# A change to a kernel

A Trainium2 kernel in raw Bass. Each change is traced through the code before it is run; then its result is given, and at the end why.

## The inputs

From the reference program:

~~~python
kernel_name = 'mk_xattn_ffn_d1_seqx_r4_78f309'
~~~

The reference program's inputs, by name, type and shape:

~~~text
x: float32 [8, 256, 256]
ctx_1024: float32 [8, 256, 256]
L0_xattn_Wq: float32 [256, 256]
L0_xattn_bq: float32 [256]
L0_xattn_Wk: float32 [256, 256]
L0_xattn_bk: float32 [256]
L0_xattn_Wv: float32 [256, 256]
L0_xattn_bv: float32 [256]
L0_xattn_Wo: float32 [256, 256]
L0_xattn_bo: float32 [256]
L0_ffn_moe_router: float32 [256, 8]
L0_ffn_moe_w13: float32 [8, 256, 1024]
L0_ffn_moe_w2: float32 [8, 512, 256]
~~~

## The kernel

This version passes the check below. Parts that the changes do not touch are left out, as marked.

~~~python
from contextlib import ExitStack
import concourse.bass as bass
from concourse import mybir
F32 = mybir.dt.float32
F32R = mybir.dt.float32r
BF16 = mybir.dt.bfloat16
I32 = mybir.dt.int32
U32 = mybir.dt.uint32
ALU = mybir.AluOpType
ACT = mybir.ActivationFunctionType
AX_X = mybir.AxisListType.X
P = 128
EPS = 1e-5
TOP = 2
def at_least(engine, semaphore, count):
    if not (isinstance(count, int) and count <= 0):
        engine.wait_ge(semaphore, count)
def own(engine, semaphore):
    engine.wait_ge(semaphore, 1)
def xattn_moe(nc, x, ctx_in, wq, bq, wk, bk, wv, bv, wo, bo, router, w13, w2, out):
    B, S, D = x.shape
    NE, _, F2 = w13.shape
    F = F2 // 2
    T = B * S
    KD = D // P
    KF = F // P
    NS = S // P
    NBLK = (TOP * T + NE * (P - 1)) // P
    NMETA = NBLK + 1
    ROWS = NE * T
    SCALE = float(D) ** -0.5
    assert KD == 2 and NS == 2 and S == 256 and F == 512 and out.shape[0] == T + P
    xn_dram = nc.dram_tensor("xn_dram", (T + P, D), F32).ap()
    table = nc.dram_tensor("token_table", (ROWS + P, 2), I32).ap()
    with ExitStack() as ctx:
        def sb(name, shape, dt=F32):
            return ctx.enter_context(nc.sbuf_tensor(name, shape, dt))
        def bank(name):
            return ctx.enter_context(nc.psum_tensor(name, [P, 512], F32))
        def sem(name):
            return ctx.enter_context(nc.semaphore(name))
        w13_hi = sb("w13_hi", [P, NE * KD * F2], F32R)
        w13_lo = sb("w13_lo", [P, NE * KD * F2], F32R)
        w13_raw = sb("w13_raw", [P, F2])
# ... lines 45 to 47 left out
        before = sb("before", [P, P], BF16)
        ones_b = sb("ones_b", [P, P], BF16)
        expert_no = sb("expert_no", [P, NS, TOP, NE])
        expert_row = sb("expert_row", [P, NS, NE])
# ... lines 52 to 54 left out
        bT = sb("bT", [P, KD, D])
# ... lines 56 to 64 left out
        c_val = sb("c_val", [P, NS, D])
        xn = sb("xn", [P, NS, D])
        xnT = sb("xnT", [P, KD, S])
        cT = sb("cT", [P, KD, S])
        qT = sb("qT", [P, KD, S])
        probs = sb("probs", [P, NS, S])
        pT = sb("pT", [P, NS, S])
        zT = sb("zT", [P, KD, S])
        x1 = sb("x1", [P, NS, D])
# ... lines 74 to 76 left out
        spare = x_res[:, 1, :].bitcast(I32).rearrange("p (c w) -> p c w", w=2)
        wq_sb, wk_sb, wv_sb, wo_sb, woT = probs, pT, zT, x1, xn2
        bq_wide, bv_wide = (x2T[:, n, :].rearrange("p (k c) -> p k c", k=KD) for n in range(2))
        st = sb("st", [P, 2, NS, 6])
# ... lines 81 to 91 left out
        top_i = sb("top_i", [P, NS, 8], U32)
        top_f = sb("top_f", [P, NS, TOP])
        onehot = sb("onehot", [P, NS, TOP, NE])
        member = sb("member", [P, NS, NE], BF16)
        so_far = sb("so_far", [P, NE], BF16)
        pos = sb("pos", [P, NS, NE])
        picked = sb("picked", [P, NS, TOP, NE])
        slot_f = sb("slot_f", [P, NS, TOP])
        slot = sb("slot", [P, NS, TOP], I32)
        gap = sb("gap", [P, NS])
        egap = sb("egap", [P, NS])
        egap1 = sb("egap1", [P, NS])
        entry = sb("entry", [P, NS, TOP, 2], I32)
        entry_f = entry[:].bitcast(F32)
        cnt = sb("cnt", [P, NE])
        over = xn[:, 0, 0:NE * (T // P)].rearrange("p (e n) -> p e n", e=NE)
# ... lines 108 to 116 left out
        tab_g = sb("tab_g", [P, 2, 2], I32)
        tab_s = sb("tab_s", [P, 2, 2], I32)
        xgT_hi = sb("xgT_hi", [P, KD, P], F32R)
        xgT_lo = sb("xgT_lo", [P, KD, P], F32R)
        xg, y = c_turn, x_ln
        sg, h = (z[:].rearrange("p k d -> p (k d)") for z in (xnT, probs))
        hT = zT[:].rearrange("p k (j c) -> p (k j) c", c=P)
        banks = [bank(f"bank{n}") for n in range(8)]
        X, C, Q, SC, PT, Z, O, M = banks
        G, U, XG, HT, Y = banks[:5]
        s_wq, s_wk, s_wv, s_wo, s_small = (sem(f"s_{n}") for n in ("wq", "wk", "wv", "wo", "small"))
        s_xl, s_xs, s_raw, s_hi, s_lo = (sem(f"s_{n}") for n in ("xl", "xs", "raw", "hi", "lo"))
        s_w2 = sem("s_w2")
        s_zeroed, s_filled = sem("s_zeroed"), sem("s_filled")
        s_const, s_pre, s_wide, s_spare = (sem(f"s_{n}") for n in ("const", "pre", "wide", "spare"))
        s_fold, s_folded = sem("s_fold"), sem("s_folded")
        s_xn, s_xnT, s_XT, s_CT, s_cT, s_cturn, s_cval = (
            sem(f"s_{n}") for n in ("xn", "xnT", "XT", "CT", "cT", "cturn", "cval"))
        s_Q, s_qT, s_QB, s_qbk, s_S, s_max, s_nb, s_exp, s_rinv = (
            sem(f"s_{n}") for n in ("Q", "qT", "QB", "qbk", "S", "max", "nb", "exp", "rinv"))
        s_PT, s_pT, s_Z, s_zT, s_O, s_x1, s_xb = (
            sem(f"s_{n}") for n in ("PT", "pT", "Z", "zT", "O", "x1", "xb"))
        s_st1, s_ve1, s_rs1, s_st2, s_ve2, s_rs2, s_xn2, s_X2, s_x2T = (
            sem(f"s_{n}") for n in ("st1", "ve1", "rs1", "st2", "ve2", "rs2", "xn2", "X2", "x2T"))
        s_bn1, s_bn2 = sem("s_bn1"), sem("s_bn2")
        s_store_x1, s_store_xn = sem("s_store_x1"), sem("s_store_xn")
        s_L, s_log, s_topv, s_topi, s_topf, s_gap, s_egap, s_eg1, s_hot, s_mem, s_acc = (
            sem(f"s_{n}") for n in ("L", "log", "topv", "topi", "topf", "gap", "egap", "eg1", "hot", "mem", "acc"))
        s_POS, s_pos, s_pick, s_slotf, s_slot, s_w0, s_w1, s_tok, s_scat = (
            sem(f"s_{n}") for n in ("POS", "pos", "pick", "slotf", "slot", "w0", "w1", "tok", "scat"))
        s_CNT, s_m, s_meta = sem("s_CNT"), sem("s_m"), sem("s_meta")
        s_tabg = [sem(f"s_tabg{n}") for n in range(2)]
        s_tabs = [sem(f"s_tabs{n}") for n in range(2)]
        s_gath = [sem(f"s_gath{n}") for n in range(2)]
        s_XG, s_xgh, s_xgl, s_G, s_U, s_silu, s_h, s_HT, s_hT, s_Y, s_y, s_add = (
            sem(f"s_{n}") for n in ("XG", "xgh", "xgl", "G", "U", "silu", "h", "HT", "hT", "Y", "y", "add"))
        x_v = x.rearrange("b (s p) d -> b p s d", p=P)
        c_v = ctx_in.rearrange("b (s p) d -> b p s d", p=P)
        w13_v = w13.rearrange("e (k p) f -> (e k) p f", p=P)
        w2_v = w2.rearrange("e (k p) d -> e p k d", p=P)
        rows_v = out[0:T].rearrange("(b s p) d -> b p s d", p=P, s=NS)
        xn_v = xn_dram[0:T].rearrange("(b s p) d -> b p s d", p=P, s=NS)
        def part(i):
            if not isinstance(i, int):
                return True, True, True, True
            return -1 <= i < B - 1, 0 <= i < B, 1 <= i <= B, 2 <= i <= B + 1
        def batches(engine, step):
            for i in range(-1, 3):
                step(i)
            with engine.Fori(3, B - 2) as i:
                step(i)
            for i in range(B - 2, B + 2):
                step(i)
        LAST_SPLIT = B + 1 + 3
        BEHIND = range(LAST_SPLIT + 1, NE * KD)
        def blocks(engine, step):
            for b in range(3):
                step(0, b)
            with engine.Fori(1, (NBLK - 3) // 2) as j:
                step(j, 1)
                step(j, 2)
            for b in range(NBLK - 2, NBLK + 1):
                step(0, b)
        assert NBLK % 2 == 1
        block = ctx.enter_context(nc.Block())
        @block.sync
        def _(sp):
            def kp(w):
                return w.rearrange("(k p) d -> p k d", p=P)
            def norm_operand(b):
                at_least(sp, s_xn, b)
                sp.dma_start(x_ln[:], x_v[b]).then_inc(s_xl, 16)
            def turn_operand(b):
                at_least(sp, s_CT, b)
                sp.dma_start(c_turn[:], c_v[b]).then_inc(s_cturn, 16)
            def raw(n):
                at_least(sp, s_lo, n)
                sp.dma_start(w13_raw[:], w13_v[n]).then_inc(s_raw, 16)
            sp.dma_start(wq_sb[:], kp(wq)).then_inc(s_wq, 16)
            sp.dma_start(wk_sb[:], kp(wk)).then_inc(s_wk, 16)
            norm_operand(0)
            turn_operand(0)
            with nc.allow_non_contiguous_dma("three bias vectors turned into columns"):
                for n, b in enumerate((bq, bk, bv)):
                    sp.dma_start(bias_col[:, n, :], b.rearrange("(k p) -> p k", p=P)).then_inc(s_small, 16)
            sp.dma_start(bo_row[0:1, :], bo.rearrange("(a d) -> a d", a=1)).then_inc(s_small, 16)
            sp.dma_start(wo_sb[:], kp(wo)).then_inc(s_wo, 16)
            sp.dma_start(wv_sb[:], kp(wv)).then_inc(s_wv, 16)
            sp.dma_start(router_sb[:], kp(router)).then_inc(s_small, 16)
            raw(0)
            norm_operand(1)
            sp.wait_ge(s_pre, 1)
# ... lines 209 to 215 left out
            turn_operand(1)
            raw(1)
            raw(2)
            def step(i):
                nxt, cur, prev, prev2 = part(i)
                p = i - 1
                more = not isinstance(i, int) or i < B - 2
                if more and cur:
                    norm_operand(i + 2)
                if cur:
                    at_least(sp, s_Z, i)
                    sp.dma_start(c_val[:], c_v[i]).then_inc(s_cval, 16)
                if more and cur:
                    turn_operand(i + 2)
                if not isinstance(i, int) or i >= 0:
                    raw(i + 3)
                if cur:
                    sp.dma_start(w2_sb[:, bass.ds(i * (KF * D), KF * D)].rearrange("p (k d) -> p k d", k=KF),
                                 w2_v[i]).then_inc(s_w2, 16)
                if prev:
                    sp.wait_ge(s_x1, p + 1)
                    sp.dma_start(rows_v[p], x1[:]).then_inc(s_store_x1, 16)
                if cur:
                    if isinstance(i, int) and i == 0:
                        sp.wait_ge(s_zeroed, 32)
                        sp.wait_ge(s_filled, 32)
                    at_least(sp, s_x1, i)
                    sp.dma_start(x_res[:], x_v[i]).then_inc(s_xs, 16)
                if prev:
                    sp.wait_ge(s_xn2, p + 1)
                    sp.dma_start(xn_v[p], xn2[:]).then_inc(s_store_xn, 16)
            batches(sp, step)
            for n in BEHIND:
                raw(n)
            def first_row(j, c):
                return sp.value_load(meta[0:1, 1, bass.ds(2 * j + c, 1)], min_val=0, max_val=ROWS)
            def rows_gather(j, c):
                r = first_row(j, c)
                sp.dma_start(tab_g[:, c % 2, :], table[bass.ds(r, P), :]).then_inc(s_tabg[c % 2], 16)
            def rows_scatter(j, c):
                r = first_row(j, c)
                sp.dma_start(tab_s[:, c % 2, :], table[bass.ds(r, P), :]).then_inc(s_tabs[c % 2], 16)
            sp.wait_ge(s_meta, 1)
            sp.wait_ge(s_scat, 16 * B * NS * TOP)
            rows_gather(0, 0)
            rows_gather(0, 1)
            def load_rows(j, c):
                b = 2 * j + c
                if not isinstance(b, int) or b + 2 < NBLK:
                    sp.wait_ge(s_gath[c % 2], 16 * (j + c // 2 + 1))
                    rows_gather(j, c + 2)
                if not isinstance(b, int) or b < NBLK:
                    at_least(sp, s_add, 16 * (b - 1))
                    rows_scatter(j, c)
            blocks(sp, load_rows)
            sp.wait_ge(s_add, 16 * NBLK)
            sp.wait_ge(s_store_x1, 16 * B)
            sp.wait_ge(s_zeroed, 32)
        @block.scalar
        def _(act):
            def folded(count, dst, src):
                act.wait_ge(s_fold, count)
                nc.scalar.activation(dst, src, ACT.Copy).then_inc(s_folded, 1)
            def high(n):
                act.wait_ge(s_raw, 16 * (n + 1))
                nc.scalar.activation(w13_hi[:, bass.ds(n * F2, F2)], w13_raw[:], ACT.Copy).then_inc(s_hi, 1)
            high(0)
            folded(1, bT[:].rearrange("p k d -> p (k d)"), Z[:])
            def step(i):
                nxt, cur, prev, prev2 = part(i)
                n, p, pp = i + 1, i - 1, i - 2
                if nxt:
                    act.wait_ge(s_XT, n + 1)
                    nc.scalar.activation(xnT[:].rearrange("p k d -> p (k d)"), X[:], ACT.Copy).then_inc(s_xnT, 1)
                if cur:
                    act.wait_ge(s_nb, i + 1)
                    at_least(act, s_rinv, i)
                    for s in range(NS):
                        nc.scalar.activation(probs[:, s, :], SC[:, s * S:(s + 1) * S], ACT.Exp,
                                             bias=nbias[:, s:s + 1], scale=SCALE,
                                             accum_out=rowsum[:, s:s + 1]).then_inc(s_exp, 1)
                if nxt:
                    act.wait_ge(s_CT, n + 1)
                    nc.scalar.activation(cT[:].rearrange("p k d -> p (k d)"), C[:], ACT.Copy).then_inc(s_cT, 1)
                if isinstance(i, int) and i == 0:
                    high(2)
                if isinstance(i, int) and i == -1:
                    folded(2, small[:], M[:, 0:2 * KD + 1])
                    folded(3, woT[:].rearrange("p k d -> p (k d)"), PT[:])
                    high(1)
                if prev2:
                    act.wait_ge(s_gap, pp + 1)
                    nc.scalar.activation(egap[:], gap[:], ACT.Exp).then_inc(s_egap, 1)
                if cur:
                    act.wait_ge(s_PT, i + 1)
                    at_least(act, s_Z, i)
                    nc.scalar.activation(pT[:].rearrange("p k d -> p (k d)"), PT[:], ACT.Copy).then_inc(s_pT, 1)
                if isinstance(i, int) and i == 0:
                    folded(5, bvo[:], O[:, 0:D])
                if nxt:
                    act.wait_ge(s_Q, n + 1)
                    for m in range(KD):
                        nc.scalar.activation(qT[:, m, :], Q[:, m * S:(m + 1) * S], ACT.Identity,
                                             bias=small[:, m:m + 1]).then_inc(s_qT, 1)
                if isinstance(i, int) and i == -1:
                    folded(4, mvo[:].rearrange("p k d -> p (k d)"), SC[:])
                if not isinstance(i, int) or i >= 0:
                    high(i + 3)
                if cur:
                    act.wait_ge(s_Z, i + 1)
                    nc.scalar.activation(zT[:].rearrange("p k d -> p (k d)"), Z[:], ACT.Copy).then_inc(s_zT, 1)
                if prev:
                    act.wait_ge(s_X2, p + 1)
                    nc.scalar.activation(x2T[:].rearrange("p k d -> p (k d)"), X[:], ACT.Copy).then_inc(s_x2T, 1)
            batches(act, step)
            for n in BEHIND:
                high(n)
            def expert(j, c):
                b = 2 * j + c
                cur = not isinstance(b, int) or b < NBLK
                nxt = not isinstance(b, int) or b + 1 < NBLK
                if cur:
                    act.wait_ge(s_G, b + 1)
                    at_least(act, s_h, b)
                    nc.scalar.activation(sg, G[:], ACT.Silu).then_inc(s_silu, 1)
                if nxt:
                    act.wait_ge(s_XG, b + 2)
                    nc.scalar.activation(xgT_hi[:].rearrange("p k d -> p (k d)"), XG[:, 0:D], ACT.Copy).then_inc(s_xgh, 1)
                if not isinstance(b, int) or b >= 1:
                    act.wait_ge(s_Y, b)
                    act.wait_ge(s_tabs[(c + 1) % 2], 16 * (j + (c - 1) // 2 + 1))
                    at_least(act, s_add, 16 * (b - 2))
                    q = (c + 1) % 2
                    nc.scalar.activation(y[:, q, :], Y[:, 0:D], ACT.Copy,
                                         scale=tab_s[:, q, 1:2].bitcast(F32)).then_inc(s_y, 1)
            act.wait_ge(s_XG, 1)
            nc.scalar.activation(xgT_hi[:].rearrange("p k d -> p (k d)"), XG[:, 0:D], ACT.Copy).then_inc(s_xgh, 1)
            blocks(act, expert)
        @block.gpsimd
        def _(pool):
# ... lines 356 to 365 left out
            kw = dict(channel_multiplier=0, allow_small_or_imprecise_dtypes=True)
            g.iota(expert_no[:], [[0, NS], [0, TOP], [1, NE]], base=0, **kw).then_inc(s_const, 1)
            g.iota(expert_row[:], [[0, NS], [T, NE]], base=0, **kw).then_inc(s_const, 1)
            g.iota(block_edge[:], [[0, NE], [P, T // P]], base=0, **kw).then_inc(s_const, 1)
            g.iota(block_no[:], [[1, NMETA], [0, NE]], base=0, **kw).then_inc(s_const, 1)
            g.iota(entry[:, :, :, 0], [[P, NS], [0, TOP]], base=-S, channel_multiplier=1).then_inc(s_tok, 1)
            def rstd_of(which, s_in, s_eps, s_out, count):
                pool.wait_ge(s_in, count)
                g.tensor_scalar(var_eps[:, which, :], mv[:, which, :, 1], EPS, None, ALU.add).then_inc(s_eps, 1)
                pool.wait_ge(s_eps, count)
                g.tensor_tensor(rstd[:, which, :], var_eps[:, which, :], minus_half[:], ALU.pow).then_inc(s_out, 1)
            pool.wait_ge(s_pre, 2)
            rstd_of(0, s_st1, s_ve1, s_rs1, 1)
            def step(i):
                nxt, cur, prev, prev2 = part(i)
                n, p, pp = i + 1, i - 1, i - 2
                more = not isinstance(i, int) or i < B - 2
                if more:
                    rstd_of(0, s_st1, s_ve1, s_rs1, i + 3)
                if prev:
                    rstd_of(1, s_st2, s_ve2, s_rs2, p + 1)
                if cur:
                    pool.wait_ge(s_xs, 16 * (i + 1))
                    if isinstance(i, int):
                        pool.wait_ge(s_folded, 5)
                    for s in range(NS):
                        g.tensor_tensor(x_res[:, s, :], x_res[:, s, :], bvo[:], ALU.add).then_inc(s_xb, 1)
                if isinstance(i, int) and i == 1:
                    pool.wait_ge(s_filled, 32)
                if prev2:
                    pool.wait_ge(s_tok, 2 * pp + 2)
                    pool.wait_ge(s_slot, pp + 1)
                    pool.wait_ge(s_w1, pp + 1)
                    own(pool, s_const)
                    for s in range(NS):
                        for k in range(TOP):
                            g.indirect_dma_start(
                                out=table[:, :], out_offset=bass.IndirectOffsetOnAxis(ap=slot[:, s, k:k + 1], axis=0),
                                in_=entry[:, s, k, :], in_offset=None).then_inc(s_scat, 16)
            batches(pool, step)
            def gather(j, c):
                q = c % 2
                pool.wait_ge(s_tabg[q], 16 * (j + c // 2 + 1))
                own(pool, s_const)
                g.indirect_dma_start(
                    out=xg[:, q, :], out_offset=None, in_=xn_dram[:, :],
                    in_offset=bass.IndirectOffsetOnAxis(ap=tab_g[:, q, 0:1], axis=0)).then_inc(s_gath[q], 16)
            pool.wait_ge(s_store_xn, 16 * B)
            pool.wait_ge(s_store_x1, 16 * B)
# ... lines 415 to 417 left out
            def expert(j, c):
                b = 2 * j + c
                if not isinstance(b, int) or b + 2 < NBLK:
                    pool.wait_ge(s_XG, b + 1)
                    gather(j, c + 2)
                if not isinstance(b, int) or b >= 1:
                    q = (c + 1) % 2
                    pool.wait_ge(s_y, b)
                    at_least(pool, s_add, 16 * (b - 1))
                    own(pool, s_const)
                    g.indirect_dma_start(
                        out=out[:, :], out_offset=bass.IndirectOffsetOnAxis(ap=tab_s[:, q, 0:1], axis=0),
                        in_=y[:, q, :], in_offset=None, compute_op=ALU.add).then_inc(s_add, 16)
            blocks(pool, expert)
        @block.vector
        def _(dve):
# ... lines 434 to 436 left out
            v.memset(ones_b[:], 1.0).then_inc(s_wide, 1)
            v.memset(so_far[:], 0.0).then_inc(s_acc, 1)
            v.memset(minus_half[:], -0.5).then_inc(s_pre, 1)
            def norm_stats(which, src, s_bn, s_out, count):
                for s in range(NS):
                    v.bn_stats(st[:, which, s, :], src(s)).then_inc(s_bn, 1)
                for s in range(NS):
                    dve.wait_ge(s_bn, NS * (count - 1) + s + 1)
                    own(dve, s_pre)
                    w = v.bn_aggr(mv[:, which, s, :], st[:, which, s, :])
                w.then_inc(s_out, 1)
            def norm_in_stats(b):
                dve.wait_ge(s_xl, 16 * (b + 1))
                at_least(dve, s_xn, b)
                norm_stats(0, lambda s: x_ln[:, s, :], s_bn1, s_st1, b + 1)
            def norm_in(b):
                dve.wait_ge(s_rs1, b + 1)
                at_least(dve, s_XT, b)
                for s in range(NS):
                    w = v.tensor_scalar(xn[:, s, :], x_ln[:, s, :], mv[:, 0, s, 0:1], rstd[:, 0, s:s + 1],
                                        ALU.subtract, ALU.mult)
                w.then_inc(s_xn, 1)
            norm_in_stats(0)
            norm_in(0)
            dve.wait_ge(s_small, 80)
            dve.wait_ge(s_wide, 2)
            for k in range(KD):
                v.tensor_scalar(bq_wide[:, k, :], ones_f[:], bias_col[:, 0, k:k + 1], None, ALU.mult).then_inc(s_wide, 1)
                v.tensor_scalar(bv_wide[:, k, :], ones_f[:], bias_col[:, 2, k:k + 1], None, ALU.mult).then_inc(s_wide, 1)
            def low(n):
                dve.wait_ge(s_hi, n + 1)
                at = bass.ds(n * F2, F2)
                v.tensor_tensor(w13_lo[:, at], w13_raw[:], w13_hi[:, at].bitcast(F32), ALU.subtract).then_inc(s_lo, 1)
            low(0)
            def step(i):
                nxt, cur, prev, prev2 = part(i)
                n, p, pp = i + 1, i - 1, i - 2
                more = not isinstance(i, int) or i < B - 2
                if cur:
                    dve.wait_ge(s_S, i + 1)
                    at_least(dve, s_nb, i)
                    v.tensor_reduce(smax[:], SC[:].rearrange("p (s k) -> p s k", s=NS), AX_X, ALU.max).then_inc(s_max, 1)
                    dve.wait_ge(s_max, 2 * i + 1)
                    dve.wait_ge(s_qbk, i + 1)
                    v.scalar_tensor_tensor(out=full_max[:], in0=smax[:], scalar=SCALE, in1=qbk[:],
                                           op0=ALU.mult, op1=ALU.add).then_inc(s_max, 1)
                    dve.wait_ge(s_max, 2 * i + 2)
                    at_least(dve, s_exp, NS * i)
                    v.tensor_tensor(nbias[:], qbk[:], full_max[:], ALU.subtract).then_inc(s_nb, 1)
                if more:
                    norm_in_stats(i + 2)
                if isinstance(i, int) and i == 0:
                    low(2)
                if prev2:
                    dve.wait_ge(s_L, pp + 1)
                    at_least(dve, s_topi, NS * pp)
# ... lines 493 to 497 left out
                    for s in range(NS):
                        dve.wait_ge(s_topv, NS * pp + s + 1)
                        own(dve, s_pre)
                        v.max_index(top_i[:, s, :], top_v[:, s, :], logits[:, s, :]).then_inc(s_topi, 1)
                    v.tensor_tensor(gap[:], top_v[:, :, 1], top_v[:, :, 0], ALU.subtract).then_inc(s_gap, 1)
                    dve.wait_ge(s_topi, NS * pp + NS)
                    v.tensor_copy(top_f[:], top_i[:, :, 0:TOP]).then_inc(s_topf, 1)
                    dve.wait_ge(s_topf, pp + 1)
                    v.tensor_tensor(onehot[:], expert_no[:], top_f[:].unsqueeze(3).to_broadcast([P, NS, TOP, NE]),
                                    ALU.is_equal).then_inc(s_hot, 1)
                    dve.wait_ge(s_hot, pp + 1)
                    at_least(dve, s_acc, NS * pp + 1)
                    v.tensor_tensor(member[:], onehot[:, :, 0, :], onehot[:, :, 1, :], ALU.add).then_inc(s_mem, 1)
                if prev:
                    dve.wait_ge(s_O, p + 1)
# ... lines 513 to 516 left out
                    for s in range(NS):
                        w = v.scalar_tensor_tensor(out=x1[:, s, :], in0=O[:, s * D:(s + 1) * D], scalar=rinv[:, s:s + 1],
                                                   in1=x_res[:, s, :], op0=ALU.mult, op1=ALU.add)
                    w.then_inc(s_x1, 1)
                if nxt:
                    dve.wait_ge(s_QB, n + 1)
                    dve.wait_ge(s_folded, 2)
                    at_least(dve, s_nb, n)
                    v.tensor_scalar(qbk[:], M[:, 32:32 + NS], small[:, 2 * KD:2 * KD + 1], SCALE,
                                    ALU.add, ALU.mult).then_inc(s_qbk, 1)
                if prev:
                    dve.wait_ge(s_x1, p + 1)
                    norm_stats(1, lambda s: x1[:, s, :], s_bn2, s_st2, p + 1)
                if more:
                    norm_in(i + 2)
                if cur:
                    dve.wait_ge(s_exp, NS * (i + 1))
                    at_least(dve, s_x1, i)
                    v.reciprocal(rinv[:], rowsum[:]).then_inc(s_rinv, 1)
                if prev:
                    dve.wait_ge(s_rs2, p + 1)
                    at_least(dve, s_store_xn, 16 * p)
                    for s in range(NS):
                        w = v.tensor_scalar(xn2[:, s, :], x1[:, s, :], mv[:, 1, s, 0:1], rstd[:, 1, s:s + 1],
                                            ALU.subtract, ALU.mult)
                    w.then_inc(s_xn2, 1)
                if prev2:
                    dve.wait_ge(s_POS, pp + 1)
                    v.tensor_tensor(pos[:].rearrange("p s e -> p (s e)"), M[:, 64:64 + NS * NE],
                                    expert_row[:].rearrange("p s e -> p (s e)"), ALU.add).then_inc(s_pos, 1)
                    dve.wait_ge(s_acc, NS * pp + 1)
                    for s in range(NS):
                        v.tensor_tensor(so_far[:], so_far[:], member[:, s, :], ALU.add).then_inc(s_acc, 1)
                        dve.wait_ge(s_acc, NS * pp + s + 2)
                    dve.wait_ge(s_pos, pp + 1)
                    for k in range(TOP):
                        w = v.tensor_tensor(picked[:, :, k, :], onehot[:, :, k, :], pos[:], ALU.mult)
                    w.then_inc(s_pick, 1)
                    dve.wait_ge(s_egap, pp + 1)
                    v.tensor_scalar(egap1[:], egap[:], 1.0, None, ALU.add).then_inc(s_eg1, 1)
                    dve.wait_ge(s_pick, pp + 1)
                    v.tensor_reduce(slot_f[:], picked[:], AX_X, ALU.add).then_inc(s_slotf, 1)
                    at_least(dve, s_scat, 16 * NS * TOP * pp)
                    dve.wait_ge(s_tok, 2 * pp + 1)
                    v.tensor_scalar(entry[:, :, :, 0], entry[:, :, :, 0], float(S), None, ALU.add).then_inc(s_tok, 2)
                    dve.wait_ge(s_slotf, pp + 1)
                    v.tensor_copy(slot[:], slot_f[:]).then_inc(s_slot, 1)
                    dve.wait_ge(s_eg1, pp + 1)
                    v.reciprocal(entry_f[:, :, 0, 1], egap1[:]).then_inc(s_w0, 1)
                    dve.wait_ge(s_w0, pp + 1)
                    v.tensor_tensor(entry_f[:, :, 1, 1], egap[:], entry_f[:, :, 0, 1], ALU.mult).then_inc(s_w1, 1)
                if isinstance(i, int) and i == -1:
                    low(1)
                if not isinstance(i, int) or i >= 0:
                    low(i + 3)
            batches(dve, step)
            def link(ins, n):
                ins.then_inc(s_m, 1)
                dve.wait_ge(s_m, n)
            dve.wait_ge(s_CNT, 1)
            link(v.tensor_copy(cnt[:], M[:, 0:NE]), 1)
            link(v.tensor_tensor(over, cnt[:].unsqueeze(2).to_broadcast([P, NE, T // P]), block_edge[:], ALU.is_gt), 2)
            link(v.tensor_reduce(nblk[:], over, AX_X, ALU.add), 3)
            link(v.tensor_tensor_scan(ends[:], ones_f[:, 0:NE], nblk[:], 0.0, ALU.mult, ALU.add), 4)
            link(v.tensor_tensor(done, block_no[:], ends[:].unsqueeze(1).to_broadcast([P, NMETA, NE]), ALU.is_ge), 5)
            link(v.tensor_tensor(done_n, done, nblk[:].unsqueeze(1).to_broadcast([P, NMETA, NE]), ALU.mult), 6)
            link(v.tensor_reduce(blk_e[:], done, AX_X, ALU.add), 7)
            link(v.tensor_reduce(blk_s[:], done_n, AX_X, ALU.add), 8)
            link(v.tensor_tensor(blk_j[:], block_no[:, :, 0], blk_s[:], ALU.subtract), 9)
            link(v.tensor_scalar(blk_j[:], blk_j[:], float(P), None, ALU.mult), 10)
            link(v.scalar_tensor_tensor(out=blk_r[:], in0=blk_e[:], scalar=float(T), in1=blk_j[:],
                                        op0=ALU.mult, op1=ALU.add), 11)
            link(v.tensor_scalar(meta[:, 0, :], blk_e[:], float(NE - 1), None, ALU.min), 12)
            v.tensor_scalar(meta[:, 1, :], blk_r[:], float(ROWS), None, ALU.min).then_inc(s_meta, 1)
            for n in BEHIND:
                low(n)
            def tokens_low(b):
                dve.wait_ge(s_xgh, b + 1)
                v.tensor_tensor(xgT_lo[:].rearrange("p k d -> p (k d)"), XG[:, 0:D],
                                xgT_hi[:].rearrange("p k d -> p (k d)").bitcast(F32), ALU.subtract).then_inc(s_xgl, 1)
            tokens_low(0)
            def expert(j, c):
                b = 2 * j + c
                if not isinstance(b, int) or b < NBLK:
                    dve.wait_ge(s_silu, b + 1)
                    dve.wait_ge(s_U, b + 1)
                    at_least(dve, s_HT, b)
                    v.tensor_tensor(h, sg, U[:], ALU.mult).then_inc(s_h, 1)
                    if not isinstance(b, int) or b + 1 < NBLK:
                        tokens_low(b + 1)
                    dve.wait_ge(s_HT, b + 1)
                    v.tensor_copy(zT[:].rearrange("p k d -> p (k d)"), HT[:]).then_inc(s_hT, 1)
            blocks(dve, expert)
        @block.tensor
        def _(pe):
            t = nc.tensor
            def turned(dst, src, cols):
                for s in range(src.shape[1]):
                    for k in range(cols):
                        w = t.transpose(dst[:, k * src.shape[1] * P + s * P:k * src.shape[1] * P + (s + 1) * P],
                                        src[:, s, k * P:(k + 1) * P], ident[:])
                return w
            def fold_biases():
                pe.wait_ge(s_small, 80)
                pe.wait_ge(s_wide, 6)
                for n, wt in ((0, wk_sb), (1, wq_sb)):
                    for m in range(KD):
                        for k in range(KD):
                            t.matmul(M[:, n * KD + m:n * KD + m + 1], wt[:, k, m * P:(m + 1) * P],
                                     bias_col[:, n, k:k + 1], start=(k == 0), stop=(k == KD - 1))
                for k in range(KD):
                    w = t.matmul(M[:, 2 * KD:2 * KD + 1], bq_wide[:, k, :], bias_col[:, 1, k:k + 1],
                                 start=(k == 0), stop=(k == KD - 1))
                w.then_inc(s_fold, 1)
            def turn_wo():
                pe.wait_ge(s_const, 4)
                pe.wait_ge(s_wo, 16)
                turned(PT, wo_sb, KD).then_inc(s_fold, 1)
            def fold_values():
                pe.wait_ge(s_wv, 16)
                pe.wait_ge(s_folded, 3)
                for m in range(KD):
                    for k in range(KD):
                        w = t.matmul(SC[:, m * D:(m + 1) * D], wv_sb[:, k, m * P:(m + 1) * P], woT[:, k, :],
                                     start=(k == 0), stop=(k == KD - 1))
                w.then_inc(s_fold, 1)
            def fold_value_bias():
                for k in range(KD):
                    t.matmul(O[:, 0:D], bv_wide[:, k, :], woT[:, k, :], start=(k == 0), stop=False)
                t.matmul(O[:, 0:D], ones_f[0:1, :], bo_row[0:1, :], start=False, stop=True).then_inc(s_fold, 1)
# ... lines 647 to 654 left out
            def step(i):
# ... lines 656 to 699 left out
                def project(m):
                    for k in range(KD):
                        w = t.matmul(Q[:, m * S:(m + 1) * S], bT[:, k, m * P:(m + 1) * P], xnT[:, k, :],
                                     start=(k == 0), stop=(k == KD - 1))
                    return w
# ... lines 705 to 720 left out
                if nxt:
                    project(1).then_inc(s_Q, 1)
                if isinstance(i, int) and i == -1:
                    fold_values()
                if isinstance(i, int) and i == 0:
                    fold_value_bias()
                if prev2:
                    pe.wait_ge(s_mem, pp + 1)
                    if nxt:
                        pe.wait_ge(s_qbk, n + 1)
                    pe.wait_ge(s_acc, NS * pp + 1)
                    for s in range(NS):
                        o = M[:, 64 + s * NE:64 + (s + 1) * NE]
                        t.matmul(o, before[:], member[:, s, :], start=True, stop=False)
                        w = t.matmul(o, ones_b[:], so_far[:], start=False, stop=(s == 0))
                        if s == 1:
                            w = t.matmul(o, ones_b[:], member[:, 0, :], start=False, stop=True)
                    w.then_inc(s_POS, 1)
                if cur:
                    pe.wait_ge(s_pT, i + 1)
                    pe.wait_ge(s_cval, 16 * (i + 1))
                    for m in range(KD):
                        for k in range(NS):
                            w = t.matmul(Z[:, m * S:(m + 1) * S], c_val[:, k, m * P:(m + 1) * P], pT[:, k, :],
                                         start=(k == 0), stop=(k == NS - 1))
                    w.then_inc(s_Z, 1)
                if prev:
                    pe.wait_ge(s_xn2, p + 1)
                    turned(X, xn2, KD).then_inc(s_X2, 1)
            batches(pe, step)
            pe.wait_ge(s_acc, NS * B + 1)
            t.matmul(M[:, 0:NE], ones_b[:], so_far[:], start=True, stop=True).then_inc(s_CNT, 1)
            def turn_tokens(j, c):
                pe.wait_ge(s_gath[c % 2], 16 * (j + c // 2 + 1))
                for k in range(KD):
                    w = t.transpose(XG[:, k * P:(k + 1) * P], xg[:, c % 2, k * P:(k + 1) * P], ident[:])
                w.then_inc(s_XG, 1)
            pe.wait_ge(s_meta, 1)
            turn_tokens(0, 0)
            pe.wait_ge(s_lo, NE * KD)
            pe.wait_ge(s_w2, 16 * NE)
            def expert_of(j, c):
                return pe.value_load(meta[0:1, 0, bass.ds(2 * j + c, 1)], min_val=0, max_val=NE - 1)
            def up(dst, e, column):
                first = True
                for x_part, w_part in ((xgT_hi, w13_hi), (xgT_hi, w13_lo), (xgT_lo, w13_hi)):
                    for k in range(KD):
                        w = t.matmul(dst[:], x_part[:, k, :], w_part[:, bass.ds(e * (KD * F2) + (k * F2 + column), F)],
                                     start=first, stop=(x_part is xgT_lo and k == KD - 1))
                        first = False
                return w
            def expert(j, c):
                b = 2 * j + c
                if not isinstance(b, int) or b < NBLK:
                    e = expert_of(j, c)
                    pe.wait_ge(s_xgl, b + 1)
                    at_least(pe, s_silu, b)
                    up(G, e, 0).then_inc(s_G, 1)
                    at_least(pe, s_h, b)
                    up(U, e, F).then_inc(s_U, 1)
                if not isinstance(b, int) or b + 1 < NBLK:
                    turn_tokens(j, c + 1)
                if not isinstance(b, int) or b >= 1:
                    e = expert_of(j, c - 1)
                    pe.wait_ge(s_hT, b)
                    at_least(pe, s_y, b - 1)
                    for k in range(KF):
                        w = t.matmul(Y[:, 0:D], hT[:, k, :], w2_sb[:, bass.ds(e * (KF * D) + k * D, D)],
                                     start=(k == 0), stop=(k == KF - 1))
                    w.then_inc(s_Y, 1)
                if not isinstance(b, int) or b < NBLK:
                    pe.wait_ge(s_h, b + 1)
                    for k in range(KF):
                        w = t.transpose(HT[:, k * P:(k + 1) * P], h[:, k * P:(k + 1) * P], ident[:])
                    w.then_inc(s_HT, 1)
            blocks(pe, expert)
_INS = ["x", "ctx_1024", "L0_xattn_Wq", "L0_xattn_bq", "L0_xattn_Wk", "L0_xattn_bk", "L0_xattn_Wv", "L0_xattn_bv",
        "L0_xattn_Wo", "L0_xattn_bo", "L0_ffn_moe_router", "L0_ffn_moe_w13", "L0_ffn_moe_w2"]
def kernel(**inputs):
# ... lines 800 to 805 left out
    for name in _INS:
        a = _np.ascontiguousarray(inputs[name])
        arrays[f"in_{name}_dram"] = a
        args.append(nc.dram_tensor(f"in_{name}_dram", a.shape, _mybir.dt.from_np(a.dtype), kind="ExternalInput").ap())
    shape = inputs["x"].shape
    tokens = shape[0] * shape[1]
    args.append(nc.dram_tensor("out_0_dram", (tokens + 128, shape[2]), _mybir.dt.float32, kind="ExternalOutput").ap())
# ... lines 813 to 816 left out
~~~

## The check

Each version is built for the chip and then run in the instruction-level simulator with its race detector on. The run must end, and the outputs must be finite and agree with the reference within bounds. A version can fail by a data race, a semaphore race, a deadlock, NaN or inf, wrong values, a read of memory that it has not written, or a refusal by the build. The simulator fills memory that was never written with NaN and refuses most reads of bytes that still belong to an earlier tile.

## Change 1, to the kernel above

~~~diff
--- before.py
+++ after.py
@@ -127,6 +127,7 @@
         s_wq, s_wk, s_wv, s_wo, s_small = (sem(f"s_{n}") for n in ("wq", "wk", "wv", "wo", "small"))
         s_xl, s_xs, s_raw, s_hi, s_lo = (sem(f"s_{n}") for n in ("xl", "xs", "raw", "hi", "lo"))
         s_w2 = sem("s_w2")
+        s_rooms = [sem("s_room_early"), sem("s_room_late")]
         s_zeroed, s_filled = sem("s_zeroed"), sem("s_filled")
         s_const, s_pre, s_wide, s_spare = (sem(f"s_{n}") for n in ("const", "pre", "wide", "spare"))
         s_fold, s_folded = sem("s_fold"), sem("s_folded")
@@ -167,8 +168,17 @@
                 step(i)
             for i in range(B - 2, B + 2):
                 step(i)
-        LAST_SPLIT = B + 1 + 3
-        BEHIND = range(LAST_SPLIT + 1, NE * KD)
+        EARLY, LATE = B + 4, B + 6
+        rooms = {EARLY: (c_val, pT), LATE: (bT, xnT)}
+        assert NE * KD == LATE + 2
+        def at_end(i):
+            return EARLY + 1 if isinstance(i, int) and i == B + 1 else i + 3
+        def through_raw(n):
+            return n - sum(n > m for m in rooms) if isinstance(n, int) else n
+        def halves_of(n):
+            if isinstance(n, int) and n in rooms:
+                return [(room[:].rearrange("p a d -> p (a d)"), c * F, F) for c, room in enumerate(rooms[n])]
+            return [(w13_raw[:], 0, F2)]
         def blocks(engine, step):
             for b in range(3):
                 step(0, b)
@@ -190,8 +200,13 @@
                 at_least(sp, s_CT, b)
                 sp.dma_start(c_turn[:], c_v[b]).then_inc(s_cturn, 16)
             def raw(n):
-                at_least(sp, s_lo, n)
+                free = n - 1 if isinstance(n, int) and n - 1 in rooms else n
+                at_least(sp, s_lo, free)
                 sp.dma_start(w13_raw[:], w13_v[n]).then_inc(s_raw, 16)
+            def raw_in_rooms(n, used, count):
+                sp.wait_ge(used, count)
+                for src, at, cols in halves_of(n):
+                    sp.dma_start(src, w13_v[n][:, at:at + cols]).then_inc(s_rooms[n == LATE], 16)
             sp.dma_start(wq_sb[:], kp(wq)).then_inc(s_wq, 16)
             sp.dma_start(wk_sb[:], kp(wk)).then_inc(s_wk, 16)
             norm_operand(0)
@@ -228,7 +243,10 @@
                 if more and cur:
                     turn_operand(i + 2)
                 if not isinstance(i, int) or i >= 0:
-                    raw(i + 3)
+                    raw(at_end(i))
+                if isinstance(i, int) and i == B:
+                    raw_in_rooms(EARLY, s_Z, B)
+                    raw_in_rooms(LATE, s_Q, B)
                 if cur:
                     sp.dma_start(w2_sb[:, bass.ds(i * (KF * D), KF * D)].rearrange("p (k d) -> p k d", k=KF),
                                  w2_v[i]).then_inc(s_w2, 16)
@@ -245,8 +263,7 @@
                     sp.wait_ge(s_xn2, p + 1)
                     sp.dma_start(xn_v[p], xn2[:]).then_inc(s_store_xn, 16)
             batches(sp, step)
-            for n in BEHIND:
-                raw(n)
+            raw(LATE + 1)
             def first_row(j, c):
                 return sp.value_load(meta[0:1, 1, bass.ds(2 * j + c, 1)], min_val=0, max_val=ROWS)
             def rows_gather(j, c):
@@ -277,13 +294,20 @@
                 act.wait_ge(s_fold, count)
                 nc.scalar.activation(dst, src, ACT.Copy).then_inc(s_folded, 1)
             def high(n):
-                act.wait_ge(s_raw, 16 * (n + 1))
-                nc.scalar.activation(w13_hi[:, bass.ds(n * F2, F2)], w13_raw[:], ACT.Copy).then_inc(s_hi, 1)
+                if isinstance(n, int) and n in rooms:
+                    act.wait_ge(s_rooms[n == LATE], 32)
+                else:
+                    act.wait_ge(s_raw, 16 * (through_raw(n) + 1))
+                for src, at, cols in halves_of(n):
+                    w = nc.scalar.activation(w13_hi[:, bass.ds(n * F2 + at, cols)], src, ACT.Copy)
+                w.then_inc(s_hi, 1)
             high(0)
             folded(1, bT[:].rearrange("p k d -> p (k d)"), Z[:])
             def step(i):
                 nxt, cur, prev, prev2 = part(i)
                 n, p, pp = i + 1, i - 1, i - 2
+                if isinstance(i, int) and i == B + 1:
+                    high(EARLY)
                 if nxt:
                     act.wait_ge(s_XT, n + 1)
                     nc.scalar.activation(xnT[:].rearrange("p k d -> p (k d)"), X[:], ACT.Copy).then_inc(s_xnT, 1)
@@ -320,7 +344,7 @@
                 if isinstance(i, int) and i == -1:
                     folded(4, mvo[:].rearrange("p k d -> p (k d)"), SC[:])
                 if not isinstance(i, int) or i >= 0:
-                    high(i + 3)
+                    high(at_end(i))
                 if cur:
                     act.wait_ge(s_Z, i + 1)
                     nc.scalar.activation(zT[:].rearrange("p k d -> p (k d)"), Z[:], ACT.Copy).then_inc(s_zT, 1)
@@ -328,8 +352,8 @@
                     act.wait_ge(s_X2, p + 1)
                     nc.scalar.activation(x2T[:].rearrange("p k d -> p (k d)"), X[:], ACT.Copy).then_inc(s_x2T, 1)
             batches(act, step)
-            for n in BEHIND:
-                high(n)
+            high(LATE)
+            high(LATE + 1)
             def expert(j, c):
                 b = 2 * j + c
                 cur = not isinstance(b, int) or b < NBLK
@@ -465,13 +489,42 @@
                 v.tensor_scalar(bv_wide[:, k, :], ones_f[:], bias_col[:, 2, k:k + 1], None, ALU.mult).then_inc(s_wide, 1)
             def low(n):
                 dve.wait_ge(s_hi, n + 1)
-                at = bass.ds(n * F2, F2)
-                v.tensor_tensor(w13_lo[:, at], w13_raw[:], w13_hi[:, at].bitcast(F32), ALU.subtract).then_inc(s_lo, 1)
+                for src, first, cols in halves_of(n):
+                    at = bass.ds(n * F2 + first, cols)
+                    w = v.tensor_tensor(w13_lo[:, at], src, w13_hi[:, at].bitcast(F32), ALU.subtract)
+                w.then_inc(s_lo, 1)
+            def rows(pp):
+                dve.wait_ge(s_POS, pp + 1)
+                v.tensor_tensor(pos[:].rearrange("p s e -> p (s e)"), M[:, 64:64 + NS * NE],
+                                expert_row[:].rearrange("p s e -> p (s e)"), ALU.add).then_inc(s_pos, 1)
+                dve.wait_ge(s_acc, NS * pp + 1)
+                for s in range(NS):
+                    v.tensor_tensor(so_far[:], so_far[:], member[:, s, :], ALU.add).then_inc(s_acc, 1)
+                    dve.wait_ge(s_acc, NS * pp + s + 2)
+                dve.wait_ge(s_pos, pp + 1)
+                for k in range(TOP):
+                    w = v.tensor_tensor(picked[:, :, k, :], onehot[:, :, k, :], pos[:], ALU.mult)
+                w.then_inc(s_pick, 1)
+                dve.wait_ge(s_egap, pp + 1)
+                v.tensor_scalar(egap1[:], egap[:], 1.0, None, ALU.add).then_inc(s_eg1, 1)
+                dve.wait_ge(s_pick, pp + 1)
+                v.tensor_reduce(slot_f[:], picked[:], AX_X, ALU.add).then_inc(s_slotf, 1)
+                at_least(dve, s_scat, 16 * NS * TOP * pp)
+                dve.wait_ge(s_tok, 2 * pp + 1)
+                v.tensor_scalar(entry[:, :, :, 0], entry[:, :, :, 0], float(S), None, ALU.add).then_inc(s_tok, 2)
+                dve.wait_ge(s_slotf, pp + 1)
+                v.tensor_copy(slot[:], slot_f[:]).then_inc(s_slot, 1)
+                dve.wait_ge(s_eg1, pp + 1)
+                v.reciprocal(entry_f[:, :, 0, 1], egap1[:]).then_inc(s_w0, 1)
+                dve.wait_ge(s_w0, pp + 1)
+                v.tensor_tensor(entry_f[:, :, 1, 1], egap[:], entry_f[:, :, 0, 1], ALU.mult).then_inc(s_w1, 1)
             low(0)
             def step(i):
                 nxt, cur, prev, prev2 = part(i)
                 n, p, pp = i + 1, i - 1, i - 2
                 more = not isinstance(i, int) or i < B - 2
+                if isinstance(i, int) and i == B + 1:
+                    low(EARLY)
                 if cur:
                     dve.wait_ge(s_S, i + 1)
                     at_least(dve, s_nb, i)
@@ -533,6 +586,9 @@
                     dve.wait_ge(s_exp, NS * (i + 1))
                     at_least(dve, s_x1, i)
                     v.reciprocal(rinv[:], rowsum[:]).then_inc(s_rinv, 1)
+                tail = isinstance(i, int) and i == B
+                if tail:
+                    rows(pp)
                 if prev:
                     dve.wait_ge(s_rs2, p + 1)
                     at_least(dve, s_store_xn, 16 * p)
@@ -540,35 +596,12 @@
                         w = v.tensor_scalar(xn2[:, s, :], x1[:, s, :], mv[:, 1, s, 0:1], rstd[:, 1, s:s + 1],
                                             ALU.subtract, ALU.mult)
                     w.then_inc(s_xn2, 1)
-                if prev2:
-                    dve.wait_ge(s_POS, pp + 1)
-                    v.tensor_tensor(pos[:].rearrange("p s e -> p (s e)"), M[:, 64:64 + NS * NE],
-                                    expert_row[:].rearrange("p s e -> p (s e)"), ALU.add).then_inc(s_pos, 1)
-                    dve.wait_ge(s_acc, NS * pp + 1)
-                    for s in range(NS):
-                        v.tensor_tensor(so_far[:], so_far[:], member[:, s, :], ALU.add).then_inc(s_acc, 1)
-                        dve.wait_ge(s_acc, NS * pp + s + 2)
-                    dve.wait_ge(s_pos, pp + 1)
-                    for k in range(TOP):
-                        w = v.tensor_tensor(picked[:, :, k, :], onehot[:, :, k, :], pos[:], ALU.mult)
-                    w.then_inc(s_pick, 1)
-                    dve.wait_ge(s_egap, pp + 1)
-                    v.tensor_scalar(egap1[:], egap[:], 1.0, None, ALU.add).then_inc(s_eg1, 1)
-                    dve.wait_ge(s_pick, pp + 1)
-                    v.tensor_reduce(slot_f[:], picked[:], AX_X, ALU.add).then_inc(s_slotf, 1)
-                    at_least(dve, s_scat, 16 * NS * TOP * pp)
-                    dve.wait_ge(s_tok, 2 * pp + 1)
-                    v.tensor_scalar(entry[:, :, :, 0], entry[:, :, :, 0], float(S), None, ALU.add).then_inc(s_tok, 2)
-                    dve.wait_ge(s_slotf, pp + 1)
-                    v.tensor_copy(slot[:], slot_f[:]).then_inc(s_slot, 1)
-                    dve.wait_ge(s_eg1, pp + 1)
-                    v.reciprocal(entry_f[:, :, 0, 1], egap1[:]).then_inc(s_w0, 1)
-                    dve.wait_ge(s_w0, pp + 1)
-                    v.tensor_tensor(entry_f[:, :, 1, 1], egap[:], entry_f[:, :, 0, 1], ALU.mult).then_inc(s_w1, 1)
+                if prev2 and not tail:
+                    rows(pp)
                 if isinstance(i, int) and i == -1:
                     low(1)
                 if not isinstance(i, int) or i >= 0:
-                    low(i + 3)
+                    low(at_end(i))
             batches(dve, step)
             def link(ins, n):
                 ins.then_inc(s_m, 1)
@@ -588,8 +621,8 @@
                                         op0=ALU.mult, op1=ALU.add), 11)
             link(v.tensor_scalar(meta[:, 0, :], blk_e[:], float(NE - 1), None, ALU.min), 12)
             v.tensor_scalar(meta[:, 1, :], blk_r[:], float(ROWS), None, ALU.min).then_inc(s_meta, 1)
-            for n in BEHIND:
-                low(n)
+            low(LATE)
+            low(LATE + 1)
             def tokens_low(b):
                 dve.wait_ge(s_xgh, b + 1)
                 v.tensor_tensor(xgT_lo[:].rearrange("p k d -> p (k d)"), XG[:, 0:D],
~~~

### Trace

1. The hunks in order.
 - New semaphore pair `s_rooms`.
 - `LAST_SPLIT`/`BEHIND` go; `EARLY`, `LATE`, `rooms`, `at_end`, `through_raw`, `halves_of` come in. They touch `c_val`, `pT`, `bT`, `xnT`.
 - SP: `raw` gets a new wait count and `raw_in_rooms` is new.
 - SP step: `raw(at_end(i))`, and at `i == B` two room loads.
 - SP tail: only `raw(LATE + 1)`.
 - ACT: `high` reads by halves and waits on `s_rooms` or a corrected `s_raw` count; `high(EARLY)` opens step B+1; the tail is `high(LATE)`, `high(LATE + 1)`.
 - DVE: `low` works by halves, the block of `prev2` becomes `rows(pp)`, `low(EARLY)` opens step B+1.
 - DVE step B: `rows(pp)` moves ahead of the `xn2` write.
 - DVE tail: `low(LATE)`, `low(LATE + 1)` after the meta chain.

2. Sizes. `w2_v[i]` is loaded for i in 0..B-1 and PE waits `16 * NE`, so B = NE. The new assertion `NE * KD == LATE + 2` reads 2·NE = B + 8, true for B = NE = 8. The later steps use B = 8, EARLY = 12, LATE = 14, 16 chunks. Each chunk is [128, 1024]. Each room is [128, 2, 256], flattened to 512 columns = F, so two rooms hold one chunk. `c * F` gives columns 0 and 512. All four rooms are F32, as is the source. No SBUF tensor is added.

3. Does each chunk run once? `at_end`: i = 0..8 gives 3..11; i = 9 gives 13. With 0, 1, 2 from the start, `w13_raw` receives 0..11, 13, 15; rooms receive 12 and 14. ACT order: 0, 1, 2, 3..11, then 12 at the head of step 9, 13 in step 9, 14, 15. DVE has the same order. Therefore `s_hi` and `s_lo` both reach n+1 exactly after chunk n, and `low`'s `s_hi, n + 1` stays correct. PE's wait for `s_lo` at 16 covers all.

4. `s_raw` counts. Chunk 11: `through_raw(11)` = 11, wait 192, the twelfth load. Chunk 13: 13-1 = 12, wait 208, the thirteenth. Chunk 15: 15-2 = 13, wait 224, the fourteenth. In the loop (i = 3..5) n is an expression for 6..8, the guards by `isinstance` return n itself, and the old count results. `n * F2 + 0` stays an offset expression of the kind `up` uses.

5. Is `w13_raw` overwritten too early? `raw(13)`: `free` = 12, so `s_lo` ≥ 12, meaning `low(11)`, its last reader, is done; ACT's reader `high(11)` is before it by `s_hi`. `raw(15)`: `free` = 14, so `low(13)` is done. Chunk 13's DMA itself landed before `high(13)`. Waiting one less than the old rule is exactly right, since chunks 12 and 14 do not live there.

6. EARLY rooms. SP at step 8 waits `s_Z` ≥ 8. The increment is on the last Z matmul of batch 7 in PE step 7:
 `t.matmul(Z[...], c_val[...], pT[...])`.
 The Trainium skill's TensorE page says matmuls complete in program order, so every read of `c_val` and `pT` is over. ACT's last `pT` write precedes it through `s_pT`; the last `c_v[i]` load through `s_cval` at 128. There is no `cur` at steps 8 and 9, so nothing rewrites either. Closed.

7. LATE rooms. SP waits `s_Q` ≥ 8. `nxt` holds for i = -1..6, eight increments by `project(1).then_inc(s_Q, 1)`. `project` reads `bT` and `xnT`. The matmul behind `s_QB` is in left-out lines and may read `xnT`; could it come after `s_Q`? All PE lines of the step after `project(1)` are printed and none is it, so in a step it is issued earlier and ended earlier. ACT's `xnT` writes precede through `s_xnT`.

8. The later alias: `sg` is `xnT`. Can Silu overwrite the right half of chunk 14 before it is split? Silu waits `s_G`; G's matmuls follow `pe.wait_ge(s_lo, NE * KD)` = 16, hence after `low(14)` and `high(14)`. `h` is `probs`, `hT` is `zT`; neither is a room. The views `done` and `done_n` are defined in left-out lines, and the meta chain writes them before `low(14)`; whether they share `bT` or `xnT` cannot be read from the text.

9. Room semaphores. `s_rooms[0]` gets two DMAs of 16 and one wait of 32; likewise `s_rooms[1]`. The Trainium skill's DMA page says the full increment means all data landed; 32 is the complete sum of the only two DMAs, so no partial mix can meet it. DVE reads rooms after `s_hi`, which follows ACT's wait. The incs on the second half alone: the Trainium skill calls ScalarE and VectorE queues strict FIFO, and the last instruction's completion covers the first half, as `norm_in` already relies on for DVE. The written halves of `w13_hi` and `w13_lo` are disjoint.

10. Engine legality. ACT Copy from F32 SBUF to F32R and DVE subtract with SBUF operands are the old instructions on 512 columns. The half-row DMA has 2048-byte contiguous runs.

11. `rows(pp)` at step 8, pp = 6. It waits `s_POS` ≥ 7. On PE the POS matmuls of step 8 are printed before `pe.wait_ge(s_xn2, p + 1)`. They wait `s_mem` ≥ 7, issued by DVE earlier in the same step, and `s_acc` ≥ 13, from step 7's rows: 1 + 2·6 = 13. `s_egap` ≥ 7: ACT waits `s_gap` there, also issued earlier, with no `xn2` dependence before it. `s_scat` ≥ 384 needs six batches of scatters, the last by Pool in step 7. `s_tok` ≥ 13 is met by step 7. PE's unprinted part of step 8 comes before POS too; it preceded no needed DVE result that is newly delayed except `xn2` of p = 7, and the printed wait on that value is later. No printed cycle.

12. Data of the move. `rows` writes `pos`, `so_far`, `picked`, `egap1`, `slot_f`, `slot`, `entry` and besides these reads M, `expert_row`, `member`, `onehot` and `egap`. The `xn2` write touches `x1`, `mv`, `rstd`. They are disjoint. The read of M now ends before `s_xn2` is raised, so a later PE write gated through `xn2` is more ordered, not less. `tail` prevents a second call at step 8; step 9 calls it once.

13. Cycles at the end. SP step 8: `raw(11)` needs `s_lo` 11, from DVE step 7; the room loads need PE steps 7 and 6. `x1` and `xn` stores follow. Step 9: ACT `high(12)` needs only `s_rooms[0]`; DVE `low(12)` follows, then gap, then ACT's egap and `high(13)`, whose load needs `s_lo` 12 from step 8. Tail: `raw(15)` needs `low(13)` at DVE's step 9. `high(14)` needs only its room DMA; `high(15)` needs `raw(15)`. DVE's meta chain needs `s_CNT`, from PE after `s_acc` = 17. SP then waits `s_meta`, which DVE raises before `low(14)`. All progress.

14. Weighing. Counts, lifetimes and progress close on the printed lines. The riskiest new access is the LATE DMA into `xnT`, closed on entry by `s_Q` ≥ B and on exit by `s_lo` at NE * KD. What remains open is the unprinted placement of `done` and `done_n`. The forecast is that the version passes.

Verdict before the run: it passes the check (chance of passing: 83 in 100).

### Result

The version passed the check.

## Why change 1 passed

A near version failed with a semaphore race:

~~~text
SemaphoreRace: Activation (I-643) waits for semaphore $111 s_rooms >= 32, which can be met by SP (I-198) (incremented it to 16), SP (I-199) (incremented it to 32) and also by SP (I-201) (incremented it to 48), SP (I-202) (incremented it to 64): on hardware the wait may pass after either.
~~~

From that version to this one (the hunks that bear on the fault; 3 others are left out):

~~~diff
--- before.py
+++ after.py
@@ -127,5 +127,6 @@
         s_wq, s_wk, s_wv, s_wo, s_small = (sem(f"s_{n}") for n in ("wq", "wk", "wv", "wo", "small"))
         s_xl, s_xs, s_raw, s_hi, s_lo = (sem(f"s_{n}") for n in ("xl", "xs", "raw", "hi", "lo"))
-        s_w2, s_rooms = sem("s_w2"), sem("s_rooms")
+        s_w2 = sem("s_w2")
+        s_rooms = [sem("s_room_early"), sem("s_room_late")]
         s_zeroed, s_filled = sem("s_zeroed"), sem("s_filled")
         s_const, s_pre, s_wide, s_spare = (sem(f"s_{n}") for n in ("const", "pre", "wide", "spare"))
@@ -206,5 +207,5 @@
                 sp.wait_ge(used, count)
                 for src, at, cols in halves_of(n):
-                    sp.dma_start(src, w13_v[n][:, at:at + cols]).then_inc(s_rooms, 16)
+                    sp.dma_start(src, w13_v[n][:, at:at + cols]).then_inc(s_rooms[n == LATE], 16)
             sp.dma_start(wq_sb[:], kp(wq)).then_inc(s_wq, 16)
             sp.dma_start(wk_sb[:], kp(wk)).then_inc(s_wk, 16)
@@ -295,5 +296,5 @@
             def high(n):
                 if isinstance(n, int) and n in rooms:
-                    act.wait_ge(s_rooms, 32 * (1 + (n == LATE)))
+                    act.wait_ge(s_rooms[n == LATE], 32)
                 else:
                     act.wait_ge(s_raw, 16 * (through_raw(n) + 1))
~~~

The easiest place to break is the count on the room loads. At `i == B` SP issues `raw_in_rooms(EARLY, s_Z, B)` and `raw_in_rooms(LATE, s_Q, B)` back to back. Each sends two DMAs of 16, and nothing makes the LATE pair wait until the EARLY pair has landed or until ACT has passed its wait for the EARLY pair.

In the near version all four raised one `s_rooms`. The message says Activation's wait for 32 can be met by I-198 and I-199 (16, 32) and also by I-201 and I-202 (48, 64). The Trainium skill's DMA page gives the chip's side: engines finish independently, so a later DMA's early increments can fill an earlier one's count. `high(EARLY)` could then read `c_val` or `pT` before its half landed.

The lines that differ are `s_rooms = [sem("s_room_early"), sem("s_room_late")]`, `.then_inc(s_rooms[n == LATE], 16)` and `act.wait_ge(s_rooms[n == LATE], 32)`. Each semaphore now receives exactly 32 in total, so 32 means that both halves landed.

Room reuse is ordered by `sp.wait_ge(used, count)` on entry. On exit, `low` follows `s_hi`, and PE waits for `s_lo` at `NE * KD` before the G matmuls that Silu's write into `xnT` depends on. Change 1 also moves `rows(pp)`; the message does not concern that move.

The trace in hindsight. The forecast was right. Step 9 decided it: two DMAs of 16 and one wait of 32 on each of `s_rooms[0]` and `s_rooms[1]`, with the full-increment rule.

Three steps leaned on left-out lines: step 7 on where the `s_QB` matmul reads `xnT`, step 8 on what `done` and `done_n` alias, and step 11 on the unprinted part of PE's step. The pass settles these doubts for the simulator: it reported neither a race on the rooms nor a deadlock from the earlier `rows(pp)`.

To carry over. When a change adds DMAs whose data is awaited in separate groups, check whether the later group is ordered after neither the earlier group's increments nor the wait for them; if so, an intermediate count on a shared semaphore does not show which group landed.
